# A change to a kernel

A Trainium2 kernel in raw Bass. Each change is traced through the code before it is run; then its result is given, and at the end why.

## The inputs

From the reference program:

~~~python
kernel_name = 'mk_gnn_preln_d2_gnn_r8_0a64fb'
~~~

The reference program's inputs, by name, type and shape:

~~~text
x: float32 [12500, 32]
src: int32 [212500]
dst: int32 [212500]
edge_attr_32: float32 [212500, 32]
edge_attr_4: float32 [212500, 4]
L0_gnn_weight: float32 [32, 32]
L0_gnn_bias: float32 [32]
L1_gnn_W1: float32 [32, 64]
L1_gnn_b1: float32 [64]
L1_gnn_W2: float32 [64, 256]
L1_gnn_b2: float32 [256]
L1_gnn_si_w0: float32 [8, 8]
L1_gnn_si_w1: float32 [8, 8]
~~~

## The kernel

This version passes the check below. Parts that the changes do not touch are left out, as marked.

~~~python
from contextlib import ExitStack
import numpy as np
import concourse.bass as bass
from concourse import mybir
ALU = mybir.AluOpType
ACT = mybir.ActivationFunctionType
F32 = mybir.dt.float32
BF16 = mybir.dt.bfloat16
I32 = mybir.dt.int32
AX = mybir.AxisListType.X
P = 128
N_NODES, N_EDGES = 12500, 212500
FEAT, HID, MUL = 32, 64, 8
BR = 4
BLOCK = P * BR
BLOCKS = -(-N_NODES // BLOCK)
NR = BLOCKS * BR
NODES = P * NR
BR_LOG, BLOCK_LOG = BR.bit_length() - 1, BLOCK.bit_length() - 1
TILES = 8
CHUNK = TILES * P
RING = 4
CHUNKS = -(-N_EDGES // (CHUNK * RING)) * RING
ITERS = CHUNKS // RING
WIN = 68
ACC_W = NODES + WIN
EARLY = 28
EARLY_ITERS = EARLY // RING
A_ITERS = EARLY // 2
A_UNITS = A_ITERS * (RING + 2)
REG_ITERS = ITERS - EARLY_ITERS
UNITS = ((0, 0), (0, 1), (1, 0), (0, 2), (0, 3), (1, 1))
LOOK = 1
N_PARAMS = 8 + RING
EPS = 1e-5
ALPHA, C110, SI_SCALE = 0.25, 1.0 / np.sqrt(3.0), 1.0 / np.sqrt(float(MUL))
HB = 16
QUAD = 4
QUADS = HB // QUAD
HBATCH = CHUNKS * TILES // HB
TABLE_PARTS = 5
PART_BLOCKS = BLOCKS // TABLE_PARTS
EARLY_LINKS = 6
MID_LINKS = 24
MW = 56
GROUP = 16
GROUP_LOG = GROUP.bit_length() - 1
GROUPS = -(-NODES // (P * GROUP))
MADE = TILES - 1
M_ALL = RING * (REG_ITERS - A_ITERS)
def gnn_program(nc, x_rows, src_all, src_chunks, src_rows, dst_all, dst_chunks, edge_t, sh_chunks,
# ... lines 52 to 55 left out
    with ExitStack() as ctx:
        def sb(name, shape, dt=F32):
            return ctx.enter_context(nc.sbuf_tensor(name, shape, dt))
        def sem(name):
            return ctx.enter_context(nc.semaphore(name))
        table1 = nc.dram_tensor("table1", [NODES, FEAT], F32).ap()
        table2 = nc.dram_tensor("table2", [NODES, FEAT], F32).ap()
        bounds = nc.dram_tensor("bounds", [2, CHUNKS], F32).ap()
        ps = ctx.enter_context(nc.psum_tensor("ps", [P, 8, 512], F32))
        W_BANK, R_BANK, H_BANK, S_BANK = 0, 2, 4, 6
        acc_a = sb("acc_a", [P, ACC_W])
        acc_b = sb("acc_b", [P, ACC_W])
        x = sb("x", [P, NR, FEAT])
        xc = sb("xc", [P, NR, FEAT])
        hn = sb("hn", [P, NR, FEAT])
        stat = sb("stat", [P, 4, NR])
# ... lines 72 to 76 left out
        iota_all = sb("iota_all", [P, P])
        part = sb("part", [P, 1])
# ... lines 79 to 81 left out
        onehot = sb("onehot", [P, 2, TILES, WIN])
# ... lines 83 to 85 left out
        hid = sb("hid", [P, 2, 512])
        q = sb("q", [P, 2, 2, 6, 4, MUL])
        vsh = sb("vsh", [P, TILES, MUL, 3])
        prod_a = sb("prod_a", [P, 2, TILES, 128])
        prod_b = sb("prod_b", [P, 2, 4, 4, MUL, MUL])
        msg_b = sb("msg_b", [P, 2, TILES, MW])
        ident = sb("ident", [P, P])
        split_s = sb("split_s", [P, 2, GROUPS, GROUP * FEAT], BF16)
        low = sb("low", [P, CHUNKS])
        first = sb("first", [P, GROUPS])
        w_l0_s = sb("w_l0_s", [FEAT + 1, FEAT + 1])
        b_l0_s = sb("b_l0_s", [P, FEAT])
        w1_s = sb("w1_s", [P, HID])
        b1_s = sb("b1_s", [HID, 1])
        w2_s = sb("w2_s", [P, 4 * MUL * MUL])
        sel_a_s = sb("sel_a_s", [P, FEAT])
        sel_b_s = sb("sel_b_s", [96, FEAT])
        hist = acc_b[:, :].bitcast(BF16)
        T_ALL = CHUNKS * TILES
        o = 0
        dig_p = msg_b[:, :, :, :].rearrange("p b t k -> p (b t k)").bitcast(BF16)[:, 0:T_ALL]
        dig_r, o = hist[:, o:o + T_ALL], o + T_ALL
        oh_p, o = hist[:, o:o + 2 * P * HB].rearrange("p (b q j t) -> p b q j t", b=2, q=QUADS, t=QUAD), o + 2 * P * HB
        oh_r, o = hist[:, o:o + 2 * NR * HB].rearrange("p (b q j t) -> p b q j t", b=2, q=QUADS, t=QUAD), o + 2 * NR * HB
# ... lines 110 to 121 left out
        early_digit = flat_b[:, 0:CHUNK].bitcast(I32)
        early_sel = flat_b[:, CHUNK:CHUNK + TILES * NR].rearrange("p (t r) -> p t r", r=NR)
        early_p = hid[:, :, :].rearrange("p b e -> p (b e)")
        early_r_all = msg_b[:, :, :, :].rearrange("p b t k -> p (b t k)")
        early_r = early_r_all[:, 0:TILES * NR].rearrange("p (t r) -> p t r", r=NR)
# ... lines 127 to 141 left out
        assert after_split + 2 * CHUNKS <= NR * FEAT
        low_i = acc_a[:, 5 * T_ALL:5 * T_ALL + CHUNKS].bitcast(I32)
        flat_q = q[:, :, :, :, :, :].rearrange("p b h g t i -> p (b h g t i)")
        early_g = flat_q[:, 0:TILES * (FEAT + 1)].rearrange("p (t f) -> p t f", f=FEAT + 1)
        later_w = 2 * CHUNKS
        later = early_r_all[0:1, 0:2 * later_w].rearrange("a (b c) -> a b c", b=2)
        early_norm = flat_q[:, TILES * (FEAT + 1):TILES * (FEAT + 2)]
        early_mean = flat_q[:, TILES * (FEAT + 2):TILES * (FEAT + 3)]
        early_x = flat_q[:, TILES * (FEAT + 3):TILES * (2 * FEAT + 3)].rearrange("p (t f) -> p t f", f=FEAT)
        src_loaded, dst_loaded, dstc_loaded, x_loaded, par_loaded = (
            sem(n) for n in ("src_loaded", "dst_loaded", "dstc_loaded", "x_loaded", "par_loaded"))
        bounds_done, bounds_out, bounds_in = sem("bounds_done"), sem("bounds_out"), sem("bounds_in")
        iota_done = sem("iota_done")
        hist_ready, hist_used, degrees_done = sem("hist_ready"), sem("hist_used"), sem("degrees_done")
        dve_chain = sem("dve_chain")
# ... lines 157 to 175 left out
        hidden_psum, hidden_ready = sem("hidden_psum"), sem("hidden_ready")
# ... lines 177 to 190 left out
        def by_block(dram):
            return dram.rearrange("(b p r) f -> p b r f", p=P, r=BR)
        def blocks_of(tile):
            return tile[:, :, :].rearrange("p (b r) f -> p b r f", r=BR)
        def wait(eng, s, value):
            if not isinstance(value, int) or value > 0:
                eng.wait_ge(s, value)
        def over_iterations(eng, body):
            body(0)
            with eng.Fori(1, ITERS - 1) as i:
                body(i)
            body(ITERS - 1)
        def final_blocks(eng, c):
            return eng.value_load(row_i[0:1, 2, bass.ds(c, 1)], min_val=0, max_val=BLOCKS - 1)
        def next_block(eng, done, final, finish):
            with eng.If(final > eng.snap(done, min_val=0, max_val=BLOCKS)):
                finish(eng.snap(done, min_val=0, max_val=BLOCKS - 1))
                eng.reg_add(done, done, 1)
        def other_blocks(eng, done, finish):
            with eng.Fori(eng.snap(done, min_val=0, max_val=BLOCKS - 1), BLOCKS) as b:
                finish(nc.s_assert_within(b, min_val=0, max_val=BLOCKS - 1))
        def counter(eng, name):
            reg = eng.alloc_register(name)
            eng.reg_mov(reg, 0)
            return reg
        def ef_of(j):
            return ef[64 * (j % 2):64 * (j % 2) + 64, 512 * (j // 2):512 * (j // 2) + 512]
        def by_column(staged):
            return staged.rearrange("f (p r) -> f r p", r=BR)
        def block_rows(dram, b):
            return by_block(dram)[:, bass.ds(b, 1), :, :].rearrange("p b r f -> p (b r) f")
        def block_columns(tile, b):
            return tile[:, bass.ds(b * BR, BR), :]
# ... lines 224 to 229 left out
        GATH = 16 * TILES
        def taken(alone):
            return TILES - 1 if alone else TILES
        def landed1(i, alone):
            first_table = GATH * EARLY_ITERS
            if alone:
                return 16 * taken(True) * i + (first_table + GATH * A_ITERS - 16 * taken(True) * (A_ITERS - 1))
            return GATH * i + (first_table + GATH)
        def landed2(i):
            return GATH * i + (landed1(REG_ITERS - 1, True) + GATH)
        def number(i, j):
            return RING * i + (j - RING * A_ITERS)
# ... lines 242 to 245 left out
        def _(sp):
# ... lines 247 to 251 left out
            sp.dma_start(dst_c, dst_chunks.rearrange("(q s) e -> q s e", s=2)).then_inc(dstc_loaded, 16)
            sp.dma_start(dst_i, dst_all).then_inc(dst_loaded, 16)
            sp.dma_start(w_l0_s[:, :], w_l0).then_inc(par_loaded, 16)
            sp.dma_start(b_l0_s[:, :], b_l0.to_broadcast([P, FEAT])).then_inc(par_loaded, 16)
            for j in range(RING):
                sp.dma_start(w1_s[32 * j:32 * j + 32, :], w1).then_inc(par_loaded, 16)
            sp.dma_start(b1_s[:, :], b1).then_inc(par_loaded, 16)
            sp.wait_ge(params_clear, 1)
            sp.dma_start(w2_s[0:HID + 1, :], w2).then_inc(par_loaded, 16)
            sp.dma_start(sel_a_s[:, :], sel_a).then_inc(par_loaded, 16)
            sp.dma_start(sel_b_s[0:64, :], sel_b).then_inc(par_loaded, 16)
            sp.dma_start(sel_b_s[64:96, :], skip_w).then_inc(par_loaded, 16)
            sp.dma_start(ident[:, :], ident_in).then_inc(par_loaded, 16)
            def load0(i):
                for j in range(RING):
                    sp.wait_ge(gathered[j], GATH * (i + 1))
                    sp.dma_start(idx[:, j, :], load_from(src_chunks, RING * i + RING + j)).then_inc(idx_in[j], 16)
            def load_key(c, j):
                row = src_rows[c:c + 1, MADE * P:] if isinstance(c, int) else src_rows[bass.ds(c, 1), MADE * P:]
                sp.dma_start(keys[:, j, :], row.to_broadcast([P, P])).then_inc(keys_in[j], 16)
            def load1(i, alone):
                for j in range(RING):
                    sp.wait_ge(gathered[j], landed1(i, alone))
                    sp.dma_start(idx[:, j, :], load_from(src_chunks, RING * i + (EARLY + RING + j))).then_inc(idx_in[j], 16)
                    if alone:
                        sp.wait_ge(key_ready, number(i, j) + 1)
                        load_key(RING * i + (EARLY + RING + j), j)
            def load_from(dram, c):
                return dram[c] if isinstance(c, int) else dram[bass.ds(c, 1)].rearrange("a p k -> (a p) k")
            with sp.Fori(0, EARLY_ITERS - 1) as i:
                load0(i)
            sp.dma_start(early_src, src_rows[0:1, :].to_broadcast([P, CHUNK])).then_inc(early_src_in, 16)
            load0(EARLY_ITERS - 1)
            sp.wait_ge(bounds_done, 2)
# ... lines 286 to 304 left out
            for j in range(RING):
                sp.wait_ge(gathered[j], landed1(REG_ITERS - 1, True))
                sp.dma_start(idx[:, j, :], src_chunks[j]).then_inc(idx_in[j], 16)
                sp.dma_start(sh[:, j, :, :], sh_chunks[j].rearrange("p (t d) -> p t d", d=4)).then_inc(sh_in[j], 16)
# ... lines 309 to 313 left out
            def store(b):
                sp.wait_ge(out_ready, b + 1)
                sp.dma_start(block_rows(out, b), block_columns(xc, b)).then_inc(out_stored, 16)
# ... lines 317 to 337 left out
            def gather(i, table, iteration, free, tiles=TILES):
                for j in range(RING):
                    pool.wait_ge(idx_in[j], 16 * (iteration + 1))
                    free(RING * i + j, j)
                    pool.sem_inc(slots_opened, 1)
                    for t in range(tiles):
                        pool.indirect_dma_start(
                            out=g[:, j, t, 0:FEAT], out_offset=None, in_=table,
                            in_offset=bass.IndirectOffsetOnAxis(ap=idx[:, j, t:t + 1], axis=0),
                        ).then_inc(gathered[j], 16)
            def kept_four_before(c, j):
                wait(pool, kept, c - RING + 1)
            def used_in(first_unit, per_iteration, position):
                def free(i):
                    return lambda c, j: pool.wait_ge(
                        onehot1_ready, first_unit + per_iteration * i + position[j] + 3)
                return free
# ... lines 355 to 370 left out
        def _(act):
            def square_root(n):
                act.wait_ge(root_asked, n)
                act.activation(root[:, :], stat[:, 1, :], ACT.Sqrt).then_inc(root_given, 1)
            def keep(i):
                for j in range(RING):
                    act.wait_ge(gathered[j], GATH * (i + 1))
                    dest = early[:, bass.ds((RING * i + j) * (TILES * FEAT), TILES * FEAT)]
                    act.activation(dest.rearrange("p (t f) -> p t f", f=FEAT), g[:, j, :, 0:FEAT],
                                   ACT.Copy).then_inc(kept, 1)
# ... lines 381 to 389 left out
            def next_sources(e):
                act.wait_ge(early_digits, e + 1)
                row = src_rows[e + 1:e + 2, :] if isinstance(e, int) else src_rows[bass.ds(e + 1, 1), :]
                act.dma_start(early_src, row.to_broadcast([P, CHUNK])).then_inc(early_src_in, 16)
            with act.Fori(0, EARLY - 1) as e:
                next_sources(e)
            def mid_block(b):
                for k in range(2):
                    act.wait_ge(root_asked, 2 * b + (3 + k))
                    act.activation(root[:, 0:BR], stat[:, 1, 0:BR], ACT.Sqrt).then_inc(root_given, 1)
                act.wait_ge(mid_go, b + 1)
                act.activation(acc_a[0:FEAT + 1, bass.ds(b * BLOCK, BLOCK)],
                               zero[0:FEAT + 1, :].to_broadcast([FEAT + 1, BLOCK]), ACT.Copy).then_inc(acc_a_clear, 1)
                act.wait_ge(table2_ready, b + 1)
                act.dma_start(block_rows(table2, b), block_columns(hn, b)).then_inc(table2_out, 16)
# ... lines 405 to 409 left out
            act.activation(hid[HID:P, :, :].rearrange("p b e -> p (b e)"),
                           zero[HID:P, :].to_broadcast([P - HID, 1024]), ACT.Copy).then_inc(acc_b_clear, 1)
            act.wait_ge(acc_b_clear, 2)
            act.activation(hid[HID:HID + 1, :, :].rearrange("p b e -> p (b e)"),
                           one[HID:HID + 1, :].to_broadcast([1, 1024]), ACT.Copy).then_inc(acc_b_clear, 1)
            blocks1 = counter(act, "act_blocks1")
            with act.Fori(A_ITERS, REG_ITERS) as i:
                next_block(act, blocks1, final_blocks(act, RING * i + (EARLY + LOOK)), mid_block)
            other_blocks(act, blocks1, mid_block)
            act.activation(acc_a[0:FEAT + 1, NODES:ACC_W],
                           zero[0:FEAT + 1, :].to_broadcast([FEAT + 1, WIN]), ACT.Copy).then_inc(acc_a_clear, 1)
            act.wait_ge(acc_b_clear, 3)
            for n in range(-(-NR // 4)):
# ... lines 423 to 426 left out
                act.activation(dest, ps[0:32, S_BANK + n % 2, 0:128 * k].rearrange("f (r p) -> f r p", p=P),
                               ACT.Copy).then_inc(turned_used, 1)
            def relu(i, j, h):
                if isinstance(i, int) and i >= ITERS:
                    return
                act.wait_ge(hidden_psum, 2 * (RING * i + j) + h + 1)
                act.activation(hid[0:HID, h, :], ps[0:HID, H_BANK + h, :], ACT.Relu,
                               bias=b1_s[:, 0:1]).then_inc(hidden_ready, 1)
            def coefs(i, j):
                if isinstance(i, int) and i >= ITERS:
                    return
                c = RING * i + j
                act.wait_ge(gathered[j], landed2(i))
                act.wait_ge(sh_in[j], 16 * (i + 1))
                wait(act, weights_used, 2 * c - 2)
                for t in range(TILES):
                    act.activation(q[:, j % 2, t // 4, 1:5, t % 4, :],
                                   g[:, j, t, 0:FEAT].rearrange("p (g i) -> p g i", i=MUL), ACT.Copy,
                                   scale=sh[:, j, t, 0:1])
                act.activation(q[:, j % 2, :, 5, :, :],
                               g[:, j, :, 0:MUL].rearrange("p (h t) i -> p h t i", h=2), ACT.Copy).then_inc(coefs_ready, 1)
            def after(i, j, n):
                return i + (j + n) // RING, (j + n) % RING
# ... lines 450 to 453 left out
            def steps(i):
                for j in range(RING):
                    relu(*after(i, j, 1), 1)
                    coefs(*after(i, j, 1))
                    relu(*after(i, j, 2), 0)
            over_iterations(act, steps)
        @block.tensor
        def _(pe):
# ... lines 462 to 465 left out
            def count(i):
                for b in range(2):
                    pe.wait_ge(hist_ready, 2 * i + b + 1)
                    for t in range(HB):
                        mm = pe.matmul(deg, oh_p[:, b, t // QUAD, :, t % QUAD],
                                       oh_r[:, b, t // QUAD, :, t % QUAD], start=False, stop=False,
                                       skip_group_check=True)
                    mm.then_inc(hist_used, 1)
            with pe.Fori(0, HBATCH // 2) as i:
                count(i)
            pe.matmul(deg, zero_b, zero_b[:, 0:NR], start=False, stop=True,
                      skip_group_check=True).then_inc(degrees_done, 1)
            def segment_sums(oh, lhs, j, b, done, layer):
                groups = [(lhs[0], 0, 0)] if layer == 0 else [(lhs[0], 0, 0), (lhs[1], 128, 1)]
                for rows, col, _ in groups:
                    for t in range(TILES):
                        r = rows(t)
                        m = r.shape[1]
                        mm = pe.matmul(ps[0:m, S_BANK + b, col:col + WIN], r, oh(t),
                                       start=(t == 0), stop=(t == TILES - 1))
                mm.then_inc(done, 1)
            def window_sums(c, lhs, j, b, done, layer):
                span = pe.value_load(row_i[0:1, 1, bass.ds(c, 1)], min_val=0, max_val=NODES)
                with pe.Fori(0, span + 1, WIN):
                    pe.reg_add(windows[layer], windows[layer], 1)
                    pe.wait_ge(opened[layer], pe.snap(windows[layer]))
                    segment_sums(lambda t: onehot[:, b, t, :], lhs, j, b, done, layer)
            def take(n, c, j, b, rows):
                pe.wait_ge(onehot1_ready, n + 1)
                wait(pe, added1, n - 1)
                window_sums(c, [rows], j, b, seg1_done, 0)
            def early_norms(e):
                pe.wait_ge(early_p_ready, e + 1)
                for t in range(TILES):
                    mm = pe.matmul(ps[:, W_BANK + t // 4, NR * (t % 4):NR * (t % 4 + 1)],
                                   early_p[:, P * t:P * (t + 1)], norm_src[:, :], start=True, stop=True)
                mm.then_inc(early_norm_psum, 1)
            def source_rows(m, b):
                if isinstance(m, int) and m >= M_ALL:
                    return
                pe.wait_ge(source_ready, m + 1)
                wait(pe, row_made, m - 1)
                for k in range(GROUPS):
                    for n in range(3):
                        mm = pe.matmul(ps[:, R_BANK + b, :], source[:, b, k, :], split[n][:, k, :],
                                       start=(k == 0 and n == 0), stop=(k == GROUPS - 1 and n == 2))
                mm.then_inc(rows_psum, 1)
            def beside_early(i):
                for pos, (is_early, k) in enumerate(UNITS):
                    n = len(UNITS) * i + pos
                    if is_early:
                        pe.wait_ge(early_g_ready, 2 * i + k + 1)
                        take(n, 2 * i + k, 0, pos % 2, lambda t: early_g[:, t, :])
                    else:
                        if UNITS[(pos + 1) % len(UNITS)][0]:
                            early_norms(2 * i + UNITS[pos + 1][1])
                        pe.wait_ge(gathered[k], landed1(i, False))
                        take(n, RING * i + (EARLY + k), k, pos % 2, lambda t: g[:, k, t, :])
            def alone(i):
                for j in range(RING):
                    source_rows(number(i, j) + 1, (j + 1) % 2)
                    pe.wait_ge(gathered[j], landed1(i, True))
                    pe.wait_ge(row_made, number(i, j) + 1)
                    take(RING * i + (A_UNITS - RING * A_ITERS + j), RING * i + (EARLY + j), j, j % 2,
                         lambda t: g[:, j, t, :])
                    if j == LOOK:
                        next_block(pe, blocks1, final_blocks(pe, RING * i + (EARLY + LOOK)), mid_block)
            blocks1 = counter(pe, "pe_blocks1")
            def mid_block(b):
                pe.wait_ge(mid_go, b + 1)
                for r in range(BR):
                    mm = pe.matmul(mid_ps[:, r, :], by_column(staged1)[:, r, :],
                                   w_l0_s[:, :], start=True, stop=True)
                mm.then_inc(mid_ready, 1)
            pe.wait_ge(acc_a_clear, 1)
            beside_early(0)
            with pe.Fori(1, A_ITERS) as i:
                beside_early(i)
            pe.wait_ge(par_loaded, 16 * N_PARAMS)
            pe.wait_ge(split_ready, 1)
            source_rows(0, 0)
# ... lines 547 to 551 left out
            for n in range(-(-NR // 4)):
                wait(pe, turned_used, n - 1)
                for r in range(4 * n, min(NR, 4 * n + 4)):
                    k = (r - 4 * n) * P
                    mm = pe.transpose(ps[0:32, S_BANK + n % 2, k:k + P], hn[:, r, :], ident[:, :])
                mm.then_inc(turned, 1)
            def half(i, j, ahead):
                j, h = j + ahead // 2, ahead % 2
                return i + j // RING, j % RING, h
            def beyond(i, j, h):
                return isinstance(i, int) and i >= ITERS
            def hidden(i, j):
                if beyond(i, j, 0):
                    return
                k = 2 * (RING * i + j)
                pe.wait_ge(ef_in[j], 16 * (i + 1))
                wait(pe, hidden_ready, k)
                for at in (0, 256):
                    for h in range(2):
                        row = 64 * (j % 2) + 32 * h
                        mm = pe.matmul(ps[0:HID, H_BANK + h, at:at + 256], w1_s[row:row + 32, :],
                                       ef[row:row + 32, 512 * (j // 2) + at:512 * (j // 2) + at + 256], start=True,
                                       stop=True, tile_position=(row, 0))
                mm.then_inc(hidden_psum, 2)
            def weights(i, j, h):
                if beyond(i, j, h):
                    return
                k = 2 * (RING * i + j) + h
                pe.wait_ge(hidden_ready, k + 1)
                wait(pe, weights_used, k - 1)
                for t in range(4):
                    mm = pe.matmul(w_ps[h][:, t, :], hid[:, h, P * t:P * t + P], w2_s[:, :], start=True, stop=True)
                mm.then_inc(weights_ready, 1)
            def messages_of(b):
                return [lambda t: prod_a[:, b, t, :], lambda t: msg_b[:, b, t, :]]
            def layer2(i):
                for j in range(RING):
                    c = RING * i + j
                    b = j % 2
                    weights(*half(i, j, 2))
                    weights(*half(i, j, 3))
                    hidden(i + (j + 2) // RING, (j + 2) % RING)
                    pe.wait_ge(messages_ready, c + 1)
                    wait(pe, added2, c - 1)
                    window_sums(c, messages_of(b), j, b, seg2_done, 1)
                    if j == LOOK:
                        next_block(pe, blocks2, final_blocks(pe, RING * i + (LOOK - 1)), out_block)
# ... lines 599 to 605 left out
            def out_block(b):
                pe.wait_ge(fin_go, b + 1)
                for r in range(BR):
                    pe.matmul(fin_ps[:, r, :], by_column(staged2[0])[:, r, :], sel_a_s[:, :],
                              start=True, stop=False)
                    mm = pe.matmul(fin_ps[:, r, :], by_column(staged2[1])[:, r, :], sel_b_s[:, :],
                                   start=False, stop=True)
                mm.then_inc(fin_ready, 1)
            over_iterations(pe, layer2)
            other_blocks(pe, blocks2, out_block)
        @block.vector
        def _(dve):
# ... lines 618 to 625 left out
            def link(ins):
                chain[0] += 1
                ins.then_inc(dve_chain, 1)
                dve.wait_ge(dve_chain, chain[0])
            def rows(ap, n):
                return ap[:, :, None].to_broadcast([P, NR, n])
# ... lines 632 to 645 left out
            def centre(x, xc, hn, link=link, number=None):
                n = x.shape[1]
                total, v = stat[:, 0, 0:n], stat[:, 1, 0:n]
                link(dve.tensor_reduce(total, x, AX, ALU.add))
                link(dve.tensor_scalar(v, total, -1.0 / FEAT, None, ALU.mult))
                link(dve.tensor_tensor(xc, x, v[:, :, None].to_broadcast([P, n, FEAT]), ALU.add))
                link(dve.tensor_tensor(hn, xc, xc, ALU.mult))
                link(dve.tensor_reduce(total, hn, AX, ALU.add))
                link(dve.tensor_scalar(v, total, 1.0 / FEAT, EPS, ALU.mult, ALU.add))
                rsqrt(v, stat[:, 2, 0:n], link, number)
# ... lines 656 to 668 left out
                                   ALU.logical_shift_left))
            link(dve.scalar_tensor_tensor(out=src_r, in0=src_i, scalar=BR - 1, in1=src_b,
                                          op0=ALU.bitwise_and, op1=ALU.bitwise_or))
            link(dve.tensor_scalar(low_i, src_i.rearrange("p (c t) -> p c t", t=TILES)[:, :, MADE],
                                   GROUP - 1, None, ALU.bitwise_and))
            link(dve.tensor_copy(low[:, :], low_i))
            for k in range(GROUPS):
                link(dve.tensor_scalar(first[:, k:k + 1], part[:, :], float(P * k), None, ALU.add))
            link(dve.tensor_copy(dig_p, src_p))
            link(dve.tensor_copy(dig_r, src_r))
            def count(i):
                for b in range(2):
                    n = 2 * i + b
                    wait(dve, hist_used, n - 1)
                    for iota, dig, oh, m in ((iota_p, dig_p, oh_p, P), (iota_r, dig_r, oh_r, NR)):
                        for k in range(QUADS):
                            ins = dve.tensor_tensor(
                                oh[:, b, k, :, :], iota,
                                dig[:, None, bass.ds(n * HB + k * QUAD, QUAD)].to_broadcast([P, m, QUAD]),
                                ALU.is_equal)
                    ins.then_inc(hist_ready, 1)
# ... lines 690 to 696 left out
            for k in range(TABLE_PARTS):
                part_r = slice(k * PART_BLOCKS * BR, (k + 1) * PART_BLOCKS * BR)
                dve.scalar_tensor_tensor(
                    out=hn[:, part_r, :], in0=xc[:, part_r, :], scalar=0.0,
                    in1=norm_src[:, part_r, None].to_broadcast([P, PART_BLOCKS * BR, FEAT]),
                    op0=ALU.max, op1=ALU.mult).then_inc(table1_ready, 1)
            dve.memset(whole[:, GROUPS - 1, :], 0.0).then_inc(whole_clear, 1)
            dve.wait_ge(dstc_loaded, 16)
            dve.tensor_reduce(mm_c[:, 0, :], dst_c, AX, ALU.min).then_inc(bounds_done, 1)
            dve.tensor_reduce(mm_c[:, 1, :], dst_c, AX, ALU.max).then_inc(bounds_done, 1)
            dve.wait_ge(dst_loaded, 16)
            link(dve.tensor_copy(dst_rel[:, :], dst_i))
# ... lines 709 to 720 left out
                link(dve.tensor_tensor(later[:, 1 - k, 0:CHUNKS], later[:, k, 0:CHUNKS],
                                       later[:, k, shift:shift + CHUNKS], ALU.min))
                shift, k = 2 * shift, 1 - k
            link(dve.tensor_copy(row_i[:, 2, :], later[:, k, 0:CHUNKS]))
            link(dve.tensor_scalar(row_i[:, 2, :], row_i[:, 2, :], BLOCK_LOG, None, ALU.logical_shift_right))
            dve.sem_inc(rows_ready, 1)
            def make_onehot(c, b, done):
                dve.tensor_tensor(onehot[:, b, :, :], iota_all[:, None, 0:WIN].to_broadcast([P, TILES, WIN]),
                                  dst_rel[:, bass.ds(c * TILES, TILES)][:, :, None].to_broadcast([P, TILES, WIN]),
                                  ALU.is_equal).then_inc(done, 1)
            def add_sums(at, b, layer, done):
                if layer == 0:
                    parts = [(acc_a, FEAT + 1, 0)]
                else:
                    parts = [(acc_a, P, 0), (acc_b, MW, 128)]
                for acc, m, col in parts:
                    here = acc[0:m, bass.ds(at, WIN)]
                    ins = dve.tensor_tensor(here, here, ps[0:m, S_BANK + b, col:col + WIN], ALU.add)
                ins.then_inc(done, 1)
            def bounds_of(c):
                return (dve.value_load(row_i[0:1, 0, bass.ds(c, 1)], min_val=0, max_val=NODES - 1),
                        dve.value_load(row_i[0:1, 1, bass.ds(c, 1)], min_val=0, max_val=NODES))
            def wait_sums(layer):
                dve.reg_add(sums[layer], sums[layer], 1)
                dve.wait_ge((seg1_done, seg2_done)[layer], dve.snap(sums[layer]))
            def more_windows(c, b, base, span, layer):
                with dve.If(span > WIN - 1):
                    dve.reg_add(copied, copied, 1)
                    dve.tensor_copy(dst_x[:, :], dst_rel[:, bass.ds(c * TILES, TILES)]).then_inc(x_copied, 1)
                    with dve.Fori(WIN, span + 1, WIN) as off:
                        dve.wait_ge(x_copied, dve.snap(copied))
                        dve.reg_add(extra, extra, 1)
                        n = dve.snap(extra)
                        dve.tensor_scalar(dst_x[:, :], dst_x[:, :], -float(WIN), None, ALU.add).then_inc(x_shifted, 1)
                        dve.wait_ge(x_shifted, n)
                        dve.tensor_tensor(onehot[:, b, :, :], iota_all[:, None, 0:WIN].to_broadcast([P, TILES, WIN]),
                                          dst_x[:, :, None].to_broadcast([P, TILES, WIN]),
                                          ALU.is_equal).then_inc(opened[layer], 1)
                        wait_sums(layer)
                        at = nc.s_assert_within(base + off, min_val=0, max_val=NODES - 1)
                        add_sums(at, b, layer, x_added)
                        dve.wait_ge(x_added, n)
            def make_source(m, j, b, load):
                if isinstance(m, int) and m >= M_ALL:
                    return
                dve.wait_ge(keys_in[j], 16 * (load + 1))
                wait(dve, source_ready, m)
                dve.tensor_scalar(key, keys[:, j, :], GROUP_LOG, None, ALU.logical_shift_right).then_inc(key_ready, 1)
                dve.wait_ge(key_ready, m + 1)
                for k in range(0, GROUPS, 2):
                    n = min(2, GROUPS - k)
                    ins = dve.tensor_tensor(source[:, b, k:k + n, :], key[:, None, :].to_broadcast([P, n, P]),
                                            first[:, k:k + n, None].to_broadcast([P, n, P]), ALU.is_equal)
                ins.then_inc(source_ready, 1)
            def choose(m, c, j, b):
                if isinstance(m, int) and m >= M_ALL:
                    return
                dve.wait_ge(rows_psum, m + 1)
                dve.scalar_tensor_tensor(
                    out=chosen.rearrange("p f b -> p b f"),
                    in0=iota_all[:, 0:GROUP, None].to_broadcast([P, GROUP, FEAT]), scalar=low[:, bass.ds(c, 1)],
                    in1=ps[:, R_BANK + b, :].rearrange("p (b f) -> p b f", f=FEAT),
                    op0=ALU.is_equal, op1=ALU.mult).then_inc(chosen_ready, 1)
                dve.wait_ge(chosen_ready, m + 1)
                dve.tensor_reduce(g[:, j, MADE, 0:FEAT], chosen, AX, ALU.add).then_inc(row_made, 1)
            def next_rows(i, j):
                m = number(i, j)
                i1, j1 = i + (j + 1) // RING, (j + 1) % RING
                i2, j2 = i + (j + 2) // RING, (j + 2) % RING
                make_source(m + 2, j2, j % 2, i2 - A_ITERS)
                choose(m + 1, RING * i1 + (EARLY + j1), j1, (j + 1) % 2)
            def early_onehots(e):
                dve.wait_ge(early_src_in, 16 * (e + 1))
                dve.tensor_scalar(early_digit, early_src, BR_LOG, P - 1, ALU.logical_shift_right,
                                  ALU.bitwise_and).then_inc(early_digits, 1)
                dve.wait_ge(early_digits, e + 1)
                dve.tensor_scalar(early_p, early_digit, part[:, 0:1], None,
                                  ALU.is_equal).then_inc(early_p_ready, 1)
                dve.tensor_tensor(early_r, iota_all[:, None, 0:NR].to_broadcast([P, TILES, NR]),
                                  dig_r[:, bass.ds(e * TILES, TILES)][:, :, None].to_broadcast([P, TILES, NR]),
                                  ALU.is_equal).then_inc(early_r_ready, 1)
                dve.wait_ge(kept, EARLY)
                dve.tensor_copy(early_x, early[:, bass.ds(e * (TILES * FEAT), TILES * FEAT)].rearrange(
                    "p (t f) -> p t f", f=FEAT)).then_inc(early_chain, 1)
                dve.wait_ge(early_chain, EARLY_LINKS * e + 1)
                dve.tensor_reduce(early_mean, early_x, AX, ALU.add).then_inc(early_chain, 1)
                dve.wait_ge(early_chain, EARLY_LINKS * e + 2)
                dve.tensor_scalar(early_mean, early_mean, -1.0 / FEAT, None, ALU.mult).then_inc(early_chain, 1)
                dve.wait_ge(early_chain, EARLY_LINKS * e + 3)
                dve.tensor_tensor(early_x, early_x, early_mean[:, :, None].to_broadcast([P, TILES, FEAT]),
                                  ALU.add).then_inc(early_chain, 1)
            def early_rows(e):
                dve.wait_ge(early_norm_psum, e + 1)
                dve.wait_ge(early_r_ready, e + 1)
                for b in range(2):
                    half = slice(4 * b, 4 * b + 4)
                    ins = dve.tensor_tensor(early_sel[:, half, :], early_r[:, half, :],
                                            ps[:, W_BANK + b, 0:4 * NR].rearrange("p (t r) -> p t r", r=NR), ALU.mult)
                ins.then_inc(early_chain, 1)
                dve.wait_ge(early_chain, EARLY_LINKS * e + 5)
                dve.tensor_reduce(early_norm, early_sel, AX, ALU.add).then_inc(early_chain, 1)
                dve.wait_ge(early_chain, EARLY_LINKS * e + 6)
                dve.scalar_tensor_tensor(
                    out=early_g[:, :, 0:FEAT],
                    in0=early_x,
                    scalar=0.0, in1=early_norm[:, :, None].to_broadcast([P, TILES, FEAT]),
                    op0=ALU.max, op1=ALU.mult).then_inc(early_g_ready, 1)
            def take(n, c, b):
                base, span = bounds_of(c)
                wait_sums(0)
                wait(dve, added1, n)
                add_sums(base, b, 0, added1)
                more_windows(c, b, base, span, 0)
                dve.sem_inc(opened[0], 1)
            def beside_early(i):
                for pos, (is_early, k) in enumerate(UNITS):
                    nxt_i, nxt_pos = (i, pos + 1) if pos + 1 < len(UNITS) else (i + 1, 0)
                    nxt_early, nxt_k = UNITS[nxt_pos]
                    if nxt_early:
                        early_onehots(2 * i + nxt_k)
                    make_onehot(2 * i + nxt_k if nxt_early else RING * nxt_i + (EARLY + nxt_k),
                                1 - pos % 2, onehot1_ready)
                    if is_early:
                        early_rows(2 * i + k)
                    take(len(UNITS) * i + pos, 2 * i + k if is_early else RING * i + (EARLY + k), pos % 2)
# ... lines 846 to 855 left out
                        def block_of_sums(b):
                            dve.wait_ge(added1, n + 1)
                            dve.sem_inc(sums_there, 1)
                            mid_block(b)
                        next_block(dve, blocks1, final, block_of_sums)
            early_r_ready, early_chain = sem("early_r_ready"), sem("early_chain")
# ... lines 862 to 864 left out
                def link(ins):
                    step[0] += 1
                    ins.then_inc(mid_chain, 1)
                    dve.wait_ge(mid_chain, b * MID_LINKS + step[0])
# ... lines 869 to 891 left out
            with dve.Fori(1, A_ITERS) as i:
                beside_early(i)
            dve.wait_ge(par_loaded, 16 * N_PARAMS)
            dve.wait_ge(table1_out, 16 * TABLE_PARTS)
            dve.wait_ge(whole_in, 32)
# ... lines 897 to 909 left out
            link(dve.tensor_scalar(w2_s[:, 64:256], w2_s[:, 64:256], float(ALPHA), None, ALU.mult))
            dve.tensor_scalar(sel_b_s[64:96, :], sel_b_s[64:96, :], float(SI_SCALE), None,
                              ALU.mult).then_inc(weights_scaled, 1)
            def d_coefs(i, j):
                c = RING * i + j
                b = j % 2
                make_onehot(c, b, onehot2_ready)
                dve.wait_ge(coefs_ready, c + 1)
                dve.tensor_tensor(vsh[:, :, :, :], g[:, j, :, MUL:FEAT].rearrange("p t (m i) -> p t i m", m=3),
                                  sh[:, j, :, None, 1:4].to_broadcast([P, TILES, MUL, 3]),
                                  ALU.mult).then_inc(vsh_ready, 1)
                dve.wait_ge(vsh_ready, c + 1)
                dve.tensor_reduce(q[:, b, :, 0, :, :], vsh[:, :, :, :].rearrange("p (h t) i m -> p h t i m", h=2),
                                  AX, ALU.add).then_inc(d_ready, 1)
            onehot2_ready = sem("onehot2_ready")
            def products(c, j, h):
                k = 2 * c + h
                b = j % 2
                w = w_ps[h]
                qt = q[:, b, h, :, :, :]
                here = prod_b[:, h, :, :, :, :]
                dve.wait_ge(weights_ready, k + 1)
                dve.tensor_tensor(
                    here[:, 0:3, :, :, :].rearrange("p m t o i -> p m t (o i)"),
                    w[:, None, :, 128:192].to_broadcast([P, 3, 4, MUL * MUL]),
                    qt[:, 2:5, :, None, :].to_broadcast([P, 3, 4, MUL, MUL]), ALU.mult)
                dve.tensor_tensor(
                    here[:, 3, :, :, :],
                    w[:, :, 192:256].rearrange("p t (o i) -> p t o i", i=MUL),
                    qt[:, 5, :, None, :].to_broadcast([P, 4, MUL, MUL]), ALU.mult).then_inc(prodb_ready, 1)
                if h == 0:
                    dve.wait_ge(d_ready, c + 1)
                dve.tensor_tensor(
                    prod_a[:, b, 4 * h:4 * h + 4, :].rearrange("p t (g i o) -> p g t i o", g=2, o=MUL),
                    w[:, :, 0:128].rearrange("p t (g i o) -> p g t i o", g=2, o=MUL),
                    qt[:, 0:2, :, :, None].to_broadcast([P, 2, 4, MUL, MUL]), ALU.mult).then_inc(weights_used, 1)
                dve.wait_ge(prodb_ready, k + 1)
                dve.tensor_reduce(
                    msg_b[:, b, 4 * h:4 * h + 4, 0:32].rearrange("p t (g o) -> p g t o", o=MUL),
                    here, AX, ALU.add).then_inc(reduced, 1)
            def finish_messages(c, j):
                b = j % 2
                dve.wait_ge(reduced, 2 * c + 2)
                dve.tensor_tensor(
                    msg_b[:, b, :, 32:56].rearrange("p t (m o) -> p t m o", m=3),
                    msg_b[:, b, :, None, 24:32].to_broadcast([P, TILES, 3, MUL]),
                    sh[:, j, :, 1:4, None].to_broadcast([P, TILES, 3, MUL]), ALU.mult).then_inc(messages_ready, 1)
            def join_sums(c, b, base, span):
                wait_sums(1)
                wait(dve, added2, c)
                add_sums(base, b, 1, added2)
                more_windows(c, b, base, span, 1)
                dve.sem_inc(opened[1], 1)
# ... lines 963 to 987 left out
            def stage(b):
                dve.tensor_copy(staged2[0], acc_a[:, bass.ds(b * BLOCK, BLOCK)])
                dve.tensor_copy(staged2[1], acc_b[0:96, bass.ds(b * BLOCK, BLOCK)]).then_inc(fin_go, 1)
            def out_block(b):
                dve.wait_ge(fin_ready, b + 1)
                dve.tensor_tensor(block_columns(xc, b), block_columns(x, b), fin_ps, ALU.add).then_inc(out_ready, 1)
            d_coefs(0, 0)
            products(0, 0, 0)
            dve.wait_ge(turned_used, -(-NR // 4))
            dve.wait_ge(acc_a_clear, BLOCKS + 2)
            over_iterations(dve, layer2)
            join_sums(CHUNKS - 1, (CHUNKS - 1) % 2, *bounds_of(CHUNKS - 1))
            dve.wait_ge(added2, CHUNKS)
            def last_blocks(b):
                stage(b)
                out_block(b)
            other_blocks(dve, blocks2, last_blocks)
def selections():
    a = np.zeros((P, FEAT), np.float32)
    b = np.zeros((64, FEAT), np.float32)
    for o in range(MUL):
        a[o::MUL, o] = 1.0
        for m in range(3):
            b[m * MUL + o, MUL + 3 * o + m] = 1.0
            b[32 + m * MUL + o, MUL + 3 * o + m] = 1.0
    return a, b
def kernel(x, src, dst, edge_attr_32, edge_attr_4, L0_gnn_weight, L0_gnn_bias, L1_gnn_W1, L1_gnn_b1,
# ... lines 1015 to 1027 left out
    mm = MUL * MUL
# ... lines 1029 to 1058 left out
    aps = {k: nc.dram_tensor(k, v.shape, mybir.dt.from_np(v.dtype), kind="ExternalInput").ap()
           for k, v in arrays.items()}
    out = nc.dram_tensor("out", (NODES, FEAT), F32, kind="ExternalOutput").ap()
# ... lines 1062 to 1065 left out
~~~

## The check

Each version is built for the chip and then run in the instruction-level simulator with its race detector on. The run must end, and the outputs must be finite and agree with the reference within bounds. A version can fail by a data race, a semaphore race, a deadlock, NaN or inf, wrong values, a read of memory that it has not written, or a refusal by the build. The simulator fills memory that was never written with NaN and refuses most reads of bytes that still belong to an earlier tile.

## Change 1, to the kernel above

~~~diff
--- before.py
+++ after.py
@@ -92,7 +92,6 @@
         ident = sb("ident", [P, P])
         split_s = sb("split_s", [P, 2, GROUPS, GROUP * FEAT], BF16)
         low = sb("low", [P, CHUNKS])
-        first = sb("first", [P, GROUPS])
         w_l0_s = sb("w_l0_s", [FEAT + 1, FEAT + 1])
         b_l0_s = sb("b_l0_s", [P, FEAT])
         w1_s = sb("w1_s", [P, HID])
@@ -100,6 +99,12 @@
         w2_s = sb("w2_s", [P, 4 * MUL * MUL])
         sel_a_s = sb("sel_a_s", [P, FEAT])
         sel_b_s = sb("sel_b_s", [96, FEAT])
+        consts = ps[:, S_BANK + 1, 256:512]
+        iota_ps = consts[:, 0:NR]
+        first_ps = consts[:, NR:NR + GROUPS]
+        part_ps = consts[:, NR + GROUPS:NR + GROUPS + 1]
+        mean_ps = consts[:, NR + 16:NR + 16 + TILES]
+        norm_ps = consts[:, NR + 24:NR + 24 + TILES]
         hist = acc_b[:, :].bitcast(BF16)
         T_ALL = CHUNKS * TILES
         o = 0
@@ -145,9 +150,7 @@
         early_g = flat_q[:, 0:TILES * (FEAT + 1)].rearrange("p (t f) -> p t f", f=FEAT + 1)
         later_w = 2 * CHUNKS
         later = early_r_all[0:1, 0:2 * later_w].rearrange("a (b c) -> a b c", b=2)
-        early_norm = flat_q[:, TILES * (FEAT + 1):TILES * (FEAT + 2)]
-        early_mean = flat_q[:, TILES * (FEAT + 2):TILES * (FEAT + 3)]
-        early_x = flat_q[:, TILES * (FEAT + 3):TILES * (2 * FEAT + 3)].rearrange("p (t f) -> p t f", f=FEAT)
+        early_x = flat_q[:, TILES * (FEAT + 1):TILES * (2 * FEAT + 1)].rearrange("p (t f) -> p t f", f=FEAT)
         src_loaded, dst_loaded, dstc_loaded, x_loaded, par_loaded = (
             sem(n) for n in ("src_loaded", "dst_loaded", "dstc_loaded", "x_loaded", "par_loaded"))
         bounds_done, bounds_out, bounds_in = sem("bounds_done"), sem("bounds_out"), sem("bounds_in")
@@ -672,8 +675,10 @@
             link(dve.tensor_scalar(low_i, src_i.rearrange("p (c t) -> p c t", t=TILES)[:, :, MADE],
                                    GROUP - 1, None, ALU.bitwise_and))
             link(dve.tensor_copy(low[:, :], low_i))
+            link(dve.tensor_copy(iota_ps, iota_all[:, 0:NR]))
+            link(dve.tensor_copy(part_ps, part[:, :]))
             for k in range(GROUPS):
-                link(dve.tensor_scalar(first[:, k:k + 1], part[:, :], float(P * k), None, ALU.add))
+                link(dve.tensor_scalar(first_ps[:, k:k + 1], part[:, :], float(P * k), None, ALU.add))
             link(dve.tensor_copy(dig_p, src_p))
             link(dve.tensor_copy(dig_r, src_r))
             def count(i):
@@ -724,8 +729,8 @@
             link(dve.tensor_copy(row_i[:, 2, :], later[:, k, 0:CHUNKS]))
             link(dve.tensor_scalar(row_i[:, 2, :], row_i[:, 2, :], BLOCK_LOG, None, ALU.logical_shift_right))
             dve.sem_inc(rows_ready, 1)
-            def make_onehot(c, b, done):
-                dve.tensor_tensor(onehot[:, b, :, :], iota_all[:, None, 0:WIN].to_broadcast([P, TILES, WIN]),
+            def make_onehot(c, b, done, iota=iota_ps):
+                dve.tensor_tensor(onehot[:, b, :, :], iota[:, None, 0:WIN].to_broadcast([P, TILES, WIN]),
                                   dst_rel[:, bass.ds(c * TILES, TILES)][:, :, None].to_broadcast([P, TILES, WIN]),
                                   ALU.is_equal).then_inc(done, 1)
             def add_sums(at, b, layer, done):
@@ -770,7 +775,7 @@
                 for k in range(0, GROUPS, 2):
                     n = min(2, GROUPS - k)
                     ins = dve.tensor_tensor(source[:, b, k:k + n, :], key[:, None, :].to_broadcast([P, n, P]),
-                                            first[:, k:k + n, None].to_broadcast([P, n, P]), ALU.is_equal)
+                                            first_ps[:, k:k + n, None].to_broadcast([P, n, P]), ALU.is_equal)
                 ins.then_inc(source_ready, 1)
             def choose(m, c, j, b):
                 if isinstance(m, int) and m >= M_ALL:
@@ -794,20 +799,20 @@
                 dve.tensor_scalar(early_digit, early_src, BR_LOG, P - 1, ALU.logical_shift_right,
                                   ALU.bitwise_and).then_inc(early_digits, 1)
                 dve.wait_ge(early_digits, e + 1)
-                dve.tensor_scalar(early_p, early_digit, part[:, 0:1], None,
+                dve.tensor_tensor(early_p, early_digit, part_ps.to_broadcast([P, CHUNK]),
                                   ALU.is_equal).then_inc(early_p_ready, 1)
-                dve.tensor_tensor(early_r, iota_all[:, None, 0:NR].to_broadcast([P, TILES, NR]),
+                dve.tensor_tensor(early_r, iota_ps[:, None, :].to_broadcast([P, TILES, NR]),
                                   dig_r[:, bass.ds(e * TILES, TILES)][:, :, None].to_broadcast([P, TILES, NR]),
                                   ALU.is_equal).then_inc(early_r_ready, 1)
                 dve.wait_ge(kept, EARLY)
                 dve.tensor_copy(early_x, early[:, bass.ds(e * (TILES * FEAT), TILES * FEAT)].rearrange(
                     "p (t f) -> p t f", f=FEAT)).then_inc(early_chain, 1)
                 dve.wait_ge(early_chain, EARLY_LINKS * e + 1)
-                dve.tensor_reduce(early_mean, early_x, AX, ALU.add).then_inc(early_chain, 1)
+                dve.tensor_reduce(mean_ps, early_x, AX, ALU.add).then_inc(early_chain, 1)
                 dve.wait_ge(early_chain, EARLY_LINKS * e + 2)
-                dve.tensor_scalar(early_mean, early_mean, -1.0 / FEAT, None, ALU.mult).then_inc(early_chain, 1)
+                dve.tensor_scalar(mean_ps, mean_ps, -1.0 / FEAT, None, ALU.mult).then_inc(early_chain, 1)
                 dve.wait_ge(early_chain, EARLY_LINKS * e + 3)
-                dve.tensor_tensor(early_x, early_x, early_mean[:, :, None].to_broadcast([P, TILES, FEAT]),
+                dve.tensor_tensor(early_x, early_x, mean_ps[:, :, None].to_broadcast([P, TILES, FEAT]),
                                   ALU.add).then_inc(early_chain, 1)
             def early_rows(e):
                 dve.wait_ge(early_norm_psum, e + 1)
@@ -818,12 +823,12 @@
                                             ps[:, W_BANK + b, 0:4 * NR].rearrange("p (t r) -> p t r", r=NR), ALU.mult)
                 ins.then_inc(early_chain, 1)
                 dve.wait_ge(early_chain, EARLY_LINKS * e + 5)
-                dve.tensor_reduce(early_norm, early_sel, AX, ALU.add).then_inc(early_chain, 1)
+                dve.tensor_reduce(norm_ps, early_sel, AX, ALU.add).then_inc(early_chain, 1)
                 dve.wait_ge(early_chain, EARLY_LINKS * e + 6)
                 dve.scalar_tensor_tensor(
                     out=early_g[:, :, 0:FEAT],
                     in0=early_x,
-                    scalar=0.0, in1=early_norm[:, :, None].to_broadcast([P, TILES, FEAT]),
+                    scalar=0.0, in1=norm_ps[:, :, None].to_broadcast([P, TILES, FEAT]),
                     op0=ALU.max, op1=ALU.mult).then_inc(early_g_ready, 1)
             def take(n, c, b):
                 base, span = bounds_of(c)
@@ -913,7 +918,7 @@
             def d_coefs(i, j):
                 c = RING * i + j
                 b = j % 2
-                make_onehot(c, b, onehot2_ready)
+                make_onehot(c, b, onehot2_ready, iota_all if isinstance(c, int) and c == 0 else iota_ps)
                 dve.wait_ge(coefs_ready, c + 1)
                 dve.tensor_tensor(vsh[:, :, :, :], g[:, j, :, MUL:FEAT].rearrange("p t (m i) -> p t i m", m=3),
                                   sh[:, j, :, None, 1:4].to_broadcast([P, TILES, MUL, 3]),
@@ -994,6 +999,7 @@
             d_coefs(0, 0)
             products(0, 0, 0)
             dve.wait_ge(turned_used, -(-NR // 4))
+            link(dve.tensor_copy(iota_ps, iota_all[:, 0:NR]))
             dve.wait_ge(acc_a_clear, BLOCKS + 2)
             over_iterations(dve, layer2)
             join_sums(CHUNKS - 1, (CHUNKS - 1) % 2, *bounds_of(CHUNKS - 1))
~~~

### Trace

1. The diff, hunk by hunk:
 - SBUF `first` goes away.
 - `consts = ps[:, S_BANK + 1, 256:512]` is PSUM bank 7, upper half. Views: `iota_ps`, `first_ps`, `part_ps`, `mean_ps`, `norm_ps`.
 - `early_norm` and `early_mean` leave `flat_q`; `early_x` moves down.
 - Setup copies `iota_ps` and `part_ps`, and writes `first_ps`.
 - `make_onehot` takes an `iota` parameter whose default is bank 7.
 - `make_source` reads `first_ps`.
 - `early_onehots` reads `part_ps` and `iota_ps`, and writes `mean_ps`.
 - `early_rows` writes and reads `norm_ps`.
 - `d_coefs` uses `iota_all` only for the Python int c == 0.
 - `iota_ps` is copied again after the `turned_used` wait.

2. Sizes. BLOCKS = ceil(12500/512) = 25, so NR = 100 and NODES = 12800. GROUPS = ceil(12800/2048) = 7. Within `consts`: iota is 0:100, first 100:107, part 107, mean 116:124, norm 124:132. All are below 256 and disjoint. `iota[:, None, 0:WIN]` needs 68 columns of 100. In SBUF, `q` holds 2·2·6·4·8 = 768 words. `early_g` takes 0:264 and `early_x` 264:520, so they do not overlap. SBUF shrinks by 7 words per partition.

3. Operand legality. The Trainium skill's PSUM page says a VectorE instruction may have at most one tensor input from PSUM, and that its writes there must be of 4-byte dtypes. `make_onehot` pairs `iota_ps` with SBUF `dst_rel`. `early_p` pairs SBUF `early_digit` with `part_ps`. `early_r` pairs `iota_ps` with `dig_r`. `make_source` pairs `key` with `first_ps`. The last `scalar_tensor_tensor` of `early_rows` pairs `early_x` with `norm_ps`. The multiplication in `early_rows` has only the W_BANK input in PSUM. Written views are F32. Every form stays within the rule.

4. Are the new names written before they are read? `link(dve.tensor_copy(iota_ps, ...))`, `part_ps` and `first_ps` are written in setup, each followed by a wait on `dve_chain`. They precede every printed reader. The wait that covers the Pool write of `iota_all` is in omitted lines and is not guessed at. `mean_ps` is written by the reduce before the scale, with chain waits e·6+2 and e·6+3. `norm_ps` is written before link 6 and read after it. The number of links stays six per e: copy, reduce, scale, add, select, reduce.

5. Does a matmul overwrite the constants? `segment_sums` writes `col:col + WIN`, which is 0:68 in layer 0 and also 128:196 in layer 1. Both lie below 256. `start=True` clears the written bits of the whole bank but no data, and VectorE reads the data. So the values survive these groups.

6. The transposes write `ps[0:32, S_BANK + n % 2, k:k + P]` with k up to 384. For n = 1, 3, ..., 23 that covers bank 7 columns 256:512 on partitions 0 to 31, so iota, first and part are destroyed there. `first_ps` and `part_ps` serve only the first layer. In layer 2, `d_coefs(0, 0)` runs before the refresh with c = 0 as an int and takes `iota_all`. The new copy follows `dve.wait_ge(turned_used, -(-NR // 4))`, that is 25, so every transpose and every ACT evacuation has ended. `over_iterations(dve, layer2)` comes afterwards. The refresh closes the stale-value question.

7. Where do `mid_ps`, `fin_ps` and `deg` lie? Their definitions are left out, so no finding is drawn from them.

8. Can PE write bank 7 while VectorE reads a constant in it? The skill requires a guard per bank × quadrant, and disjoint columns still collide. First trip of `beside_early`, pos 1 (n = 1):
 - At pos 0 VectorE issues `make_onehot` for unit 1 into onehot slot 1, incrementing `onehot1_ready` to 2.
 - It then takes unit 0, raising `added1` to 1 and incrementing `opened[0]`.
 - PE at n = 1 waits `onehot1_ready` ≥ 2, `added1` ≥ 0 (skipped), the gather, and the `opened` count. It then runs eight matmuls into `ps[0:33, S_BANK + 1, 0:68]`, bank 7, quadrants 0 and 1.
 - VectorE at pos 1 issues `early_onehots(0)`, which reads `part_ps` over 1024 elements and `iota_ps` over 800. It then issues `make_onehot(..., 0, ...)`, reading `iota_ps` over 8·68 elements.
 - Only after those does it reach `take` and `wait_sums(0)`, the wait on `seg1_done`.

9. Is there an edge between the two sides of step 8? Before unit 1 PE runs `early_norms(0)`, because `UNITS[2]` is early. It waits `early_p_ready` ≥ 1, so the `part_ps` read has completed. The `early_r` read of `iota_ps` is issued after that increment, and `make_onehot` for unit 2 later still. PE waits for neither before the unit 1 matmuls: `onehot1_ready` ≥ 2 is met by the previous onehot, and `early_r_ready` is waited on by VectorE alone. The chain's `mean_ps` reduce, scale and add also access bank 7 here. Nothing orders them against PE.

10. Another unit: pos 3, n = 3, `(0, 2)`, again slot 1. PE does no `early_norms` before it, as `UNITS[4]` is `(0, 3)`. PE needs `onehot1_ready` ≥ 4, given during pos 2, and writes bank 7. VectorE at pos 3 meanwhile issues `make_onehot` for unit 4 from `iota_ps`, with `seg1_done` not yet awaited. The two streams are meant to overlap, and both touch bank 7 in quadrants 0 and 1. Pos 5 of a middle trip repeats it, and so does the last trip.

11. Did the old code have this overlap? It read `iota_all` and `part` in SBUF, and `add_sums` read `S_BANK + b` only after `wait_sums`, while PE worked in the other S bank. The bank alternation guarded it, and the new constants live in one of the alternating banks. `alone` and `layer2` are partly left out. `make_source` on `first_ps` and `make_onehot` in `d_coefs` have the same exposure, but the finding does not need them.

12. Deadlock and semaphores. The added link copies increment `dve_chain` together with `chain[0]`, so the counts stay matched. No wait is removed. The extra link after `turned_used` waits only on VectorE's own copy.

13. Weighing: shapes, operands, values and the refresh hold. The unclosed place is bank 7, where PE's matmul writes at odd units are unordered with VectorE reads of `iota_ps` and accesses of `mean_ps`, from the first trip on. The bytes are disjoint, so a check by byte alone would miss it and the numbers would agree. A check by bank would report it. The forecast is a PSUM bank conflict, with that doubt kept in the number.

Verdict before the run: it fails with a data race (chance of passing: 36 in 100).

### Result

The version failed with a data race.

~~~text
PsumBankConflict: PSUM bank conflict (core 0): PE WRITE(ps) and the earlier DVE READ(ps) both use PSUM bank 7, partitions 0-31, and nothing orders them: the earlier instruction is DVE instruction #905 and engine PE is only synchronized with DVE instructions through #904.
Prior Instruction I-4545 : DVE TensorTensor out=[dt.float32@msg_b_set:[[896, 128], [1, 800]]] in=[dt.float32@ps_set+3840:[[4096, 128], [0, 8], [1, 100]], dt.bfloat16@acc_b_set:[[25736, 128], [1, 8], [0, 100]]] op=AluOpType.is_equal  update:S[early_r_ready]++1
Current Instruction I-2169 :  PE Matmult wait:S[opened0]>=R[PE_PE_pe_windows0_snap_2166] out=[dt.float32@ps_set+3584:[[4096, 33], [1, 68]]] in=[dt.float32@onehot_set+544:[[1088, 128], [1, 68]], dt.float32@g_set+264:[[1056, 128], [1, 33]]] start_tensor_calc=True stop_tensor_calc=False tile_size=(128, 64) tile_position=(0, 0) 
~~~

## Trying a fix

Steps 8 and 9 found it: DVE #905 is the `early_r` read of `iota_ps` at 3840 = 7·512 + 256; PE's write at 3584 = 7·512, with `onehot` and `g` slot 1, is unit 1. Constants need a bank PE leaves alone; layer 2 needs SBUF.

~~~diff
--- before.py
+++ after.py
@@ -100,5 +100,5 @@
         sel_a_s = sb("sel_a_s", [P, FEAT])
         sel_b_s = sb("sel_b_s", [96, FEAT])
-        consts = ps[:, S_BANK + 1, 256:512]
+        consts = ps[:, H_BANK + 1, 380:512]
         iota_ps = consts[:, 0:NR]
         first_ps = consts[:, NR:NR + GROUPS]
@@ -919,5 +919,5 @@
                 c = RING * i + j
                 b = j % 2
-                make_onehot(c, b, onehot2_ready, iota_all if isinstance(c, int) and c == 0 else iota_ps)
+                make_onehot(c, b, onehot2_ready, iota_all)
                 dve.wait_ge(coefs_ready, c + 1)
                 dve.tensor_tensor(vsh[:, :, :, :], g[:, j, :, MUL:FEAT].rearrange("p t (m i) -> p t i m", m=3),
@@ -1000,5 +1000,4 @@
             products(0, 0, 0)
             dve.wait_ge(turned_used, -(-NR // 4))
-            link(dve.tensor_copy(iota_ps, iota_all[:, 0:NR]))
             dve.wait_ge(acc_a_clear, BLOCKS + 2)
             over_iterations(dve, layer2)
~~~

The printed first-layer matmuls use W, R and S banks, so bank 5 separates them from the constants; 380:512 holds exactly 132 words. Layer 2's `hidden` writes both H banks without waiting for VectorE's one-hots, hence `iota_all` there and no refresh. `hidden` likely starts after the last middle block, which follows the last constant read. The risk is the left-out `mid_ps` or `deg` overlapping these columns; an overlap would give wrong values or a conflict. Chance of passing: 74 in 100.

The patched version passed the check.

The run confirms the patched version under the simulator; it was not run on a chip. The patch cures the fault but gives up `iota_ps` in layer 2. "Constants need a bank PE leaves alone; layer 2 needs SBUF" is too strong: waits that order PE's writes against VectorE's reads would also do, and PE does write bank 5 in layer 2. "The printed first-layer matmuls use W, R and S banks" is unproven: `mid_block` writes `mid_ps`, whose bank is left out. The start of `hidden` was also a guess, since its first calls are left out.

## Why change 1 failed

The deciding rule is the Trainium skill's, on its PSUM page: a TensorE write and a VectorE read of one bank × quadrant at once raise `PSUM_COLLISION`, disjoint columns included, and readers mostly get wrong data. Before the change these operands lay in SBUF, and the S banks alternated under `seg1_done`, `added1` and `opened`. A chip would be harmed when the two overlap in time.

The trace in hindsight. The forecast was right, by the right cause. Steps 8 and 9 decided it.

Step 10 is false in "Pos 5 of a middle trip repeats it": that unit is early, and PE waits `early_g_ready` ≥ 2i + 2. VectorE gives it after that position's `make_onehot`, in a strict FIFO, and from there to `wait_sums(0)` it reads no constant. Step 13's "at odd units" is too wide for the same reason: within `beside_early` the printed lines expose positions 1 and 3.

Step 7 left the places of `mid_ps`, `fin_ps` and `deg` open, and step 11 did not trace `alone` and `layer2`; the message is silent on them, and the pass of the patched version does not show where they lie. The result settles step 13's doubt: the checker compares by bank.

To carry over. When operands of one engine move into a PSUM bank that another engine also uses, check that a wait on one side or the other orders every pair of their accesses to the same bank × quadrant, whatever the columns.
